# A change to a kernel

A Trainium2 kernel in raw Bass. Each change is traced through the code before it is run; then its result is given, and at the end why.

## The inputs

From the reference program:

~~~python
kernel_name = 'mk_seq_postln_d1_jaxref_r8_6379e1'
_drawn_inputs = setup_inputs
def setup_inputs(seed: int=0):
    np.random.seed(seed)
    _w = jnp.asarray
    def _L0_attn_setup():
        import jax, jax.numpy as jnp
        import numpy as np
        B, S, D_MODEL = (4, 256, 128)
        NUM_HEADS, HEAD_DIM = (16, 64)
        EPS = 1e-06
        key = jax.random.key(seed)
        ks = jax.random.split(key, 6)
        hd = NUM_HEADS * HEAD_DIM
        scale_in = 1.0 / np.sqrt(D_MODEL)
        scale_hd = 1.0 / np.sqrt(hd)
        return {'x': jax.random.normal(ks[0], (B, S, D_MODEL), dtype=jnp.float32), 'w_q': jax.random.normal(ks[1], (D_MODEL, hd), dtype=jnp.float32) * scale_in, 'w_k': jax.random.normal(ks[2], (D_MODEL, hd), dtype=jnp.float32) * scale_in, 'w_v': jax.random.normal(ks[3], (D_MODEL, hd), dtype=jnp.float32) * scale_in, 'w_proj': jax.random.normal(ks[4], (hd, D_MODEL), dtype=jnp.float32) * scale_hd, 'b_proj': jax.random.normal(ks[5], (D_MODEL,), dtype=jnp.float32) * 0.01, 'ln_gamma': jnp.ones((D_MODEL,), dtype=jnp.float32), 'ln_beta': jnp.zeros((D_MODEL,), dtype=jnp.float32)}
    _L0_attn_in = _L0_attn_setup()
    def _L0_ffn_setup():
        import jax, jax.numpy as jnp
        import numpy as np
        DIM = 128
        HIDDEN = 384
        SCALE = 1.0 / 127.0
        def _dequant(w_int, dtype):
            return w_int.astype(dtype) * jnp.asarray(SCALE, dtype)
        key = jax.random.key(seed)
        k_x, k_g, k_u, k_d = jax.random.split(key, 4)
        x = jax.random.normal(k_x, (4, 256, DIM), dtype=jnp.float32)
        w_gate = jax.random.randint(k_g, (HIDDEN, DIM), -127, 128, dtype=jnp.int32)
        w_up = jax.random.randint(k_u, (HIDDEN, DIM), -127, 128, dtype=jnp.int32)
        w_down = jax.random.randint(k_d, (DIM, HIDDEN), -127, 128, dtype=jnp.int32)
        return {'x': x, 'w_gate': w_gate, 'w_up': w_up, 'w_down': w_down}
    _L0_ffn_in = _L0_ffn_setup()
    _d = {'L0_attn_x': _L0_attn_in['x'], 'L0_attn_w_q': _L0_attn_in['w_q'], 'L0_attn_w_k': _L0_attn_in['w_k'], 'L0_attn_w_v': _L0_attn_in['w_v'], 'L0_attn_w_proj': _L0_attn_in['w_proj'], 'L0_attn_b_proj': _L0_attn_in['b_proj'], 'L0_attn_ln_gamma': _L0_attn_in['ln_gamma'], 'L0_attn_ln_beta': _L0_attn_in['ln_beta'], 'L0_ffn_w_gate': _L0_ffn_in['w_gate'], 'L0_ffn_w_up': _L0_ffn_in['w_up'], 'L0_ffn_w_down': _L0_ffn_in['w_down']}
    _x0 = _d['L0_attn_x']
    _d['L0_attn_x'] = jax.random.normal(jax.random.fold_in(jax.random.key(seed), 1), (4, 1024, 128), dtype=_x0.dtype)
    del _x0
    return _d
def setup_inputs(seed=0):
    import zlib
    import numpy as np
    out = dict(_drawn_inputs(seed))
    spreads = {'L0_attn_ln_gamma': (1.0, 0.2), 'L0_attn_ln_beta': (0.0, 0.1)}
    factors = {'L0_attn_b_proj': 6.191}
    for name, (base, spread) in spreads.items():
        noise = np.random.default_rng([zlib.crc32(name.encode()), seed]).standard_normal(out[name].shape)
        drawn = base * np.exp(spread * noise) if base else spread * noise
        out[name] = jnp.asarray(drawn.astype(out[name].dtype))
    for name, factor in factors.items():
        out[name] = (out[name] * factor).astype(out[name].dtype)
    return out
~~~

## The kernel

This version passes the check below. Parts that the changes do not touch are left out, as marked.

~~~python
from contextlib import ExitStack
import concourse.bass as bass
from concourse import mybir
F32 = mybir.dt.float32
F16 = mybir.dt.float16
I32 = mybir.dt.int32
ALU = mybir.AluOpType
ACT = mybir.ActivationFunctionType
AX_X = mybir.AxisListType.X
ROWS = (slice(0, 64), slice(64, 128))
def attention_ffn_program(nc, x, w_q, w_k, w_v, w_proj, b_proj, ln_gamma, ln_beta, w_gate, w_up, w_down, out):
    B, S, D = x.shape
    HD = w_q.shape[1]
    HIDDEN = w_gate.shape[0]
    DH = 64
    T = B * S
    TILES = T // 128
    KT = S // 128
    PB = HD // 128
    PAIRS = B * PB
    HB = HIDDEN // 128
    GROUP = 512
    GT = GROUP // 128
    GROUPS = T // GROUP
    STEPS = 2 * KT
    RING = KT
    ADDS = KT - 1
    W_SCALE = 64.0
    Q_SCALE = DH ** -0.5 / W_SCALE
    MAXJ = 2 * KT
    assert D == 128 and S == 1024 and DH * 2 == 128 and PB == 8
    with ExitStack() as ctx:
        def sb(name, shape, dt):
            return ctx.enter_context(nc.sbuf_tensor(name, shape, dt))
        def sem(name):
            return ctx.enter_context(nc.semaphore(name))
        x_tok = sb("x_tok", [128, T], F32)
        y_tok = sb("y_tok", [128, T], F32)
        x_split = sb("x_split", [128, B, 2, S], F16)
        w_split = sb("w_split", [128, PB, 6, 128], F16)
        x_slot = sb("x_slot", [128, 2, S], F16)
        w_slot = [sb(f"w_slot{s}", [128, 6, 128], F16) for s in range(2)]
        wp_slot = [sb(f"wp_slot{s}", [128, D], F32) for s in range(2)]
        q_hi = [sb(f"q_hi{s}", [128, S], F16) for s in range(2)]
        q_lo = [sb(f"q_lo{s}", [128, S], F16) for s in range(2)]
        k_hi = [sb(f"k_hi{s}", [128, S], F16) for s in range(2)]
        k_lo = [sb(f"k_lo{s}", [128, S], F16) for s in range(2)]
        m_tile = [sb(f"m_tile{s}", [128, S], F16) for s in range(2)]
        v_slot = [sb(f"v_slot{s}", [128, KT, 128], F32) for s in range(2)]
# ... lines 50 to 58 left out
        inv_dram = nc.dram_tensor("inv_dram", [2, S], F32)
# ... lines 60 to 69 left out
        wu_t = sb("wu_t", [128, HB, 128], F32)
        wd_t = sb("wd_t", [128, HB, 128], F32)
        stage = probs[:, :, :, :].rearrange("p r h n -> p (r h n)")
        w_stage = [stage[:, k * HD:(k + 1) * HD] for k in range(3)]
        ffn_int = [stage[:, 3 * HD + k * HIDDEN:3 * HD + (k + 1) * HIDDEN].bitcast(I32) for k in range(3)]
        ffn_f = [stage[:, 3 * HD + (3 + k) * HIDDEN:3 * HD + (4 + k) * HIDDEN] for k in range(3)]
        sil = stage[:, 0:HB * GROUP]
        h_buf = [stage[:, (1 + s) * HB * GROUP:(2 + s) * HB * GROUP] for s in range(2)]
        x1_buf = [a[0][:, :].bitcast(F32) for a in (q_hi, q_lo)]
        x1_t = [a[0][:, :].bitcast(F32) for a in (k_hi, k_lo)]
        spare = x_split[:, :, :, :].rearrange("p b l n -> p (b l n)").bitcast(F32)
        t_buf, r1_buf, r2_buf, out_buf = ([spare[:, (2 * k + s) * GROUP:(2 * k + s + 1) * GROUP] for s in range(2)]
                                          for k in range(4))
        parts = [[sb(f"parts{k}{s}", [128, GT, 6], F32) for s in range(2)] for k in range(3)]
        mean_var = [[sb(f"mean_var{k}{s}", [128, GT, 2], F32) for s in range(2)] for k in range(3)]
        rstd = [[sb(f"rstd{k}{s}", [128, GT], F32) for s in range(2)] for k in range(3)]
# ... lines 86 to 88 left out
        EPS = (1e-6, 1e-5, 1e-5)
        eps_tile = [sb(f"eps_tile{k}", [128, GT], F32) for k in range(3)]
        ps = ctx.enter_context(nc.psum_tensor("ps", [128, 4096], F32))
# ... lines 92 to 95 left out
        side = ps[:, 5 * 512:7 * 512]
        x_ps = [ps[:, b % 2 * S:(b % 2 + 1) * S] for b in range(B)]
        ffn_ps = [bank[k][:, 0:HIDDEN] for k in (4, 0, 2)]
        late = ps[:, 4 * 512:6 * 512]
        gate_ps = bank[0:2 * HB:2]
        up_ps = bank[1:2 * HB:2]
        down_ps, turn_ps = bank[6:8]
# ... lines 103 to 150 left out
        projected = sem("projected")
        y_added = sem("y_added")
# ... lines 153 to 163 left out
        x1_turned = sem("x1_turned")
        x1_t_kept = sem("x1_t_kept")
        gated = sem("gated")
        silu_done = sem("silu_done")
        h_ready = sem("h_ready")
        downed = sem("downed")
        r2_ready = sem("r2_ready")
        out_ready = sem("out_ready")
        out_free = [sem(f"out_free{s}") for s in range(2)]
        LAST = PAIRS - 1
        VISITS = {8: range(0, 8), 15: range(8, 16)}
        MAX_AHEAD = {0: 0, 1: 1, 2: 2, 4: 3, 5: 4, 6: 5, 7: 6, 8: 7, 9: 9, 10: 10, 11: 11, 13: 12, 14: 13, 15: 14}
        MAX_BEHIND = {8: 8, 15: 15}
        assert sorted([*MAX_AHEAD.values(), *MAX_BEHIND.values()]) == list(range(MAXJ))
        SPREAD_AT = 8
        TURN_BEFORE = 11
        RING_USERS = ["K", "O", "V", "S0", "S1", "S2", "S3", "S4", "S5", "S6", "S7", "S8", "SPREAD", "S9", "S10", "S11",
                      "S12", "S13", "S14", "S15"]
        def ring_of(user):
            return ring_ps[RING_USERS.index(user) % 2]
        def ring_before(user, absent):
            at = RING_USERS.index(user) - 2
            while at >= 0 and RING_USERS[at] in absent:
                at -= 2
            return RING_USERS[at] if at >= 0 else None
        def adds_to(step):
            return step // KT * ADDS + max(step % KT, 1)
        block = ctx.enter_context(nc.Block())
        class Pair:
            def __init__(self, eng, i, off):
                self.eng, self.i, self.off, self.kept = eng, i, off, {}
            def times(self, n, more=0):
                if isinstance(self.i, int):
                    return (2 * self.i + self.off) * n + more
                if n not in self.kept:
                    self.kept[n] = self.eng.snap(self.i * (2 * n))
                return self.kept[n] + (self.off * n + more)
            def second(self, n, more=0):
                if isinstance(self.i, int):
                    return (2 * self.i + self.off) // 2 * n + more
                key = ("half", n)
                if key not in self.kept:
                    self.kept[key] = self.eng.snap(self.i * n)
                return self.kept[key] + (self.off // 2 * n + more)
            def batch(self, n, more=0):
                if isinstance(self.i, int):
                    return (2 * self.i + self.off) // PB * n + more
                return self.eng.snap((self.i + self.off // 2) // (PB // 2) * n + more)
            def step(self, by):
                other = Pair(self.eng, self.i, self.off + by)
                other.kept = self.kept
                return other
            def batch_cols(self):
                if isinstance(self.i, int):
                    b = (2 * self.i + self.off) // PB
                    return slice(b * S, (b + 1) * S)
                return bass.ds(self.eng.snap((self.i + self.off // 2) // (PB // 2) * S), S)
            def cols(self):
                if isinstance(self.i, int):
                    g = 2 * self.i + self.off
                    return slice(g * GROUP, (g + 1) * GROUP)
                return bass.ds(self.times(GROUP), GROUP)
            @property
            def number(self):
                return 2 * self.i + self.off if isinstance(self.i, int) else None
            @property
            def begin(self):
                return isinstance(self.i, int) and 2 * self.i + self.off < 1
            @property
            def early(self):
                return isinstance(self.i, int) and 2 * self.i + self.off < 2
            @property
            def parity(self):
                return self.off % 2
        def over_pairs(eng, pair, last_pair):
            for k in range(3):
                pair(Pair(eng, k // 2, k % 2), k, False)
            with eng.Fori(1, (PAIRS - 2) // 2) as i:
                kept = {}
                for off in (1, 2):
                    this = Pair(eng, i, off)
                    this.kept = kept
                    pair(this, 2, False)
            last_pair(Pair(eng, LAST // 2, LAST % 2))
        def over_groups(eng, step):
            for number in range(GROUPS + 1):
                def has(k, number=number):
                    return 0 <= number + k < GROUPS
                step(Pair(eng, 0, number), has)
        def split_tiles(a):
            return a.rearrange("p (t d) -> p t d", d=D)
# ... lines 255 to 257 left out
        def _(sp):
# ... lines 259 to 269 left out
            def fetch_w(m):
                sp.dma_start(w_slot[m % 2][:, :, :], w_split[:, m % PB, :, :]).then_inc(w_here[m % 2], 16)
            def fetch_wp(m):
                if m >= 2:
                    sp.wait_ge(projected, m - 1)
                sp.dma_start(wp_slot[m % 2][:, :], w_proj[m % PB * 128:(m % PB + 1) * 128, :])\
                  .then_inc(wp_here[m % 2], 16)
            def fetch_sums(q):
                sp.wait_ge(sum_kept, q + 1)
                if q:
                    sp.wait_ge(inverted, q)
                for h in range(2):
                    sp.dma_start(sum_t[:, h, :], row_sum[64 * h:64 * h + 1, :].rearrange("a (p t) -> a p t", p=128))\
                      .then_inc(sum_t_here, 16)
            def spread_inverse(q):
                sp.wait_ge(inverted, q + 1)
                if q:
                    sp.wait_ge(inv_here, 32 * q)
                sp.dma_start(inv_dram.rearrange("h (p t) -> p h t", p=128), inv_t[:, :, :]).then_inc(inv_in_dram, 16)
                sp.wait_ge(inv_in_dram, 16 * (q + 1))
                if q:
                    sp.wait_ge(o_normed, q)
                for h in range(2):
                    sp.dma_start(row_inv[ROWS[h], :], inv_dram[h:h + 1, :].to_broadcast([64, S]))\
                      .then_inc(inv_here, 16)
            def place_max(n):
                sp.wait_ge(m_rows, n + 1)
                if n < 2:
                    sp.wait_ge(padded, 3)
                else:
                    sp.wait_ge(scores, STEPS * (n - 1))
                for h in range(2):
                    sp.dma_start(m_tile[n % 2][64 * h:64 * h + 1, :].rearrange("a (t n) -> a t n", n=128),
                                 max_rows[KT * h:KT * (h + 1), :]).then_inc(m_here[n % 2], 16)
            fetch_w(1)
            place_max(0)
            for p in range(PAIRS):
# ... lines 307 to 312 left out
                if n < LAST and n % PB == PB - 1:
# ... lines 314 to 316 left out
                    sp.wait_ge(v_proj, n + 1)
                    sp.dma_start(x_slot[:, :, :], x_split[:, (n + 1) // PB, :, :]).then_inc(x_here, 16)
                if p >= 1:
                    fetch_sums(p - 1)
# ... lines 321 to 334 left out
        def _(pool):
# ... lines 336 to 346 left out
            for b in range(B):
# ... lines 348 to 351 left out
                pool.tensor_tensor(y_tok[:, cols].rearrange("p (t d) -> p t d", d=D), tiles,
                                   b_all[:, :].unsqueeze(1).to_broadcast(over), ALU.add).then_inc(y_begun, 1)
                pool.wait_ge(x_turned, b + 1)
                pool.wait_ge(y_begun, 2 * b + 1)
                pool.tensor_tensor(tiles, tiles, beta_all[:, :].unsqueeze(1).to_broadcast(over), ALU.add)\
                    .then_inc(y_begun, 1)
            def pair(p, behind, last):
                g0, g1 = Pair(pool, 0, 0), Pair(pool, 0, 1)
                heads = slice(0, 1) if last else slice(0, 2)
                for c in range(2):
                    tot = prob_sum[p.parity][:, c, heads, :]
                    for kt in range(1, KT):
                        done = c * ADDS + kt
                        pool.wait_ge(exped, p.times(STEPS, c * KT + kt + 1))
                        if kt == 1 and behind == 2:
                            pool.wait_ge(sum_low, p.times(2, -2))
                        if kt == 1:
                            a = probs[:, 0, heads, :]
                        else:
                            pool.wait_ge(summed, p.times(2 * ADDS, done - 1))
                            a = tot
                        pool.tensor_tensor(tot, a, probs[:, kt, heads, :], ALU.add).then_inc(summed, 1)
                        if last and done == 7:
                            rstd_of(g0, 0, True)
                        if last and done == 8:
                            add_x(g0)
                        if last and done == 11:
                            rstd_of(g0, 1, False)
                            rstd_of(g1, 0, True)
                if last:
                    add_x(g1)
            def rstd_of(g, k, shifted):
                s = g.parity
                mean, var = mean_var[k][s][:, :, 0], mean_var[k][s][:, :, 1]
                pool.wait_ge(norm_stats[k], g.times(1, 1))
                pool.tensor_tensor(rstd[k][s][:, :], var, eps_tile[k][:, :], ALU.add).then_inc(eps_added[k], 1)
                if shifted:
                    pool.tensor_tensor(shift[k][s][:, :], zeros[:, :], mean, ALU.subtract)\
                        .then_inc(mean_negated[k], 1)
                pool.wait_ge(eps_added[k], g.times(1, 1))
                pool.tensor_tensor(rstd[k][s][:, :], rstd[k][s][:, :], minus_half[:, :], ALU.pow)\
                    .then_inc(rstd_done[k], 1)
                if shifted:
                    pool.wait_ge(mean_negated[k], g.times(1, 1))
                    pool.wait_ge(rstd_done[k], g.times(1, 1))
                    pool.tensor_tensor(shift[k][s][:, :], shift[k][s][:, :], rstd[k][s][:, :], ALU.mult)\
                        .then_inc(shift_done[k], 1)
            def add_x(g):
                s = g.parity
                pool.wait_ge(t_ready, g.times(1, 1))
                tiles = split_tiles(t_buf[s])
                pool.tensor_tensor(tiles, tiles, gamma_all[:, :].unsqueeze(1).to_broadcast([128, GT, D]), ALU.mult)\
                    .then_inc(gamma_done, 1)
                pool.wait_ge(gamma_done, g.times(1, 1))
                pool.tensor_tensor(r1_buf[s], t_buf[s], x_tok[:, g.cols()], ALU.add).then_inc(r1_ready, 1)
            def group(g, has):
                if has(1):
                    rstd_of(g.step(1), 1, False)
                if has(2):
                    rstd_of(g.step(2), 0, True)
                    add_x(g.step(2))
                if has(-1):
                    rstd_of(g.step(-1), 2, True)
# ... lines 415 to 418 left out
        def _(act):
# ... lines 420 to 428 left out
            def split_w(k):
                act.wait_ge(qkv_loaded[k], 16)
                act.activation(w_split[:, :, 2 * k, :], w_stage[k].rearrange("p (j n) -> p j n", n=128),
                               ACT.Copy, scale=W_SCALE).then_inc(w_high, 1)
            def split_x(b):
                act.wait_ge(x_turned, b + 1)
                act.activation(x_split[:, b, 0, :], x_ps[b], ACT.Copy).then_inc(x_high, 1)
            def keep_q(n):
                act.wait_ge(q_proj, n.times(1, 1))
                act.activation(q_hi[n.parity][:, :], side, ACT.Copy, scale=Q_SCALE).then_inc(q_high, 1)
            def keep_k(n, src, first=False):
                act.wait_ge(k_proj, n.times(1, 1))
                if not first:
                    act.wait_ge(scores, n.times(STEPS, -STEPS))
                act.activation(k_hi[n.parity][:, :], src, ACT.Copy, scale=1 / W_SCALE).then_inc(k_high, 1)
            def keep_v(n, src, first=False):
                act.wait_ge(v_proj, n.times(1, 1))
                if not first:
                    act.wait_ge(weighed, n.times(STEPS, -STEPS))
                act.activation(v_slot[n.parity][:, :, :], src.rearrange("p (t n) -> p t n", n=128), ACT.Copy,
                               scale=1 / W_SCALE).then_inc(v_kept, 1)
            def keep_max_rows(n, first=False):
                act.wait_ge(m_turned, n.times(1, 1))
                if not first:
                    before = n.step(-1)
                    act.wait_ge(m_here[before.parity], before.second(32, 32))
                act.activation(max_rows[:, :], side_bank[2][0:2 * KT, 0:128], ACT.Copy).then_inc(m_rows, 1)
# ... lines 456 to 468 left out
            def keep_o(q, c, first):
                act.wait_ge(weighed, q.times(STEPS, (c + 1) * KT))
                if not first and c == 0:
                    act.wait_ge(o_normed, q.times(1, -1))
                act.activation(o_raw[q.parity][:, c * GROUP:(c + 1) * GROUP], o_ps, ACT.Copy).then_inc(o_kept, 1)
            def split_sum(q, c, last=False):
                act.wait_ge(summed, q.times(2 * ADDS, (c + 1) * ADDS))
                if last:
                    act.wait_ge(summed_late, (c + 1) * ADDS)
                if not q.begin:
                    act.wait_ge(sum_spread, q.times(1))
                act.activation(sum_split[:, 0, c, :, :], prob_sum[q.parity][:, c, :, :], ACT.Copy).then_inc(sum_high, 1)
            def keep_sum(q, src, first):
                act.wait_ge(sum_spread, q.times(1, 1))
                if not first:
                    act.wait_ge(sum_t_here, q.times(32))
                act.activation(row_sum[:, :], src, ACT.Copy).then_inc(sum_kept, 1)
# ... lines 486 to 504 left out
            def pair(p, behind, last):
                n, q = p.step(1), p.step(-1)
                first = behind == 0
                if not last:
                    keep_k(n, ring_of("K"), first)
                    keep_q(n)
                    keep_v(n, ring_of("V"), first)
                for step in range(STEPS):
                    exp(p, step, first, last)
                    if step == 7 and behind:
                        split_sum(q, 0)
                        split_sum(q, 1)
                    if step == 8:
                        keep_o(p, 0, behind < 2)
                    if step == SPREAD_AT and behind:
                        keep_sum(q, ring_of("SPREAD"), behind == 1)
                    if step == 11 and last:
                        first_norm(Pair(act, 0, 0))
                if not last:
                    keep_max_rows(n)
                keep_o(p, 1, False)
            def apply(g, k, dst, src, done):
                s = g.parity
                act.wait_ge(shift_done[k], g.times(1, 1))
                for t in range(GT):
                    last = act.activation(dst[:, t, :], src[:, t, :], ACT.Identity, bias=shift[k][s][:, t:t + 1],
                                          scale=rstd[k][s][:, t:t + 1])
                last.then_inc(done, 1)
            def first_norm(g):
                if not g.early:
                    act.wait_ge(r1_ready, g.times(1, -1))
                apply(g, 0, split_tiles(t_buf[g.parity]), split_tiles(y_tok[:, g.cols()]), t_ready)
            def third_norm(g):
                s = g.parity
                act.wait_ge(out_free[s], g.second(16, 16))
                apply(g, 2, split_tiles(out_buf[s]), split_tiles(r2_buf[s]), out_ready)
            def turn_kept(g):
                act.wait_ge(x1_turned, g.times(1, 1))
                act.activation(x1_t[g.parity], turn_ps, ACT.Copy).then_inc(x1_t_kept, 1)
            def silu(g, j):
                act.wait_ge(gated, g.times(HB, j + 1))
                if not g.begin:
                    act.wait_ge(h_ready, g.times(HB, j + 1 - HB))
                act.activation(sil[:, j * GROUP:(j + 1) * GROUP], gate_ps[j], ACT.Silu).then_inc(silu_done, 1)
            def group(g, has):
                if has(0):
                    silu(g, 0)
                if g.number == 1:
                    split_sum(end, 0, True)
                    split_sum(end, 1, True)
                if g.number == 2:
                    keep_sum(end, late, False)
                if has(2):
                    first_norm(g.step(2))
                if has(0):
                    silu(g, 1)
                if has(1):
                    turn_kept(g.step(1))
                if has(0):
                    silu(g, 2)
                if has(-1):
                    third_norm(g.step(-1))
            over_pairs(act, pair, lambda p: pair(p, 2, True))
            end = Pair(act, LAST // 2, LAST % 2)
            turn_kept(Pair(act, 0, 0))
            first_norm(Pair(act, 0, 1))
            over_groups(act, group)
        @block.tensor
        def _(pe):
            pe.wait_ge(made, 4)
            def turn_x(b):
                pe.wait_ge(x_loaded[b], 16)
                if b >= 2:
                    pe.wait_ge(x_high, b - 1)
                    pe.wait_ge(x_low, b - 1)
                for t in range(KT):
                    cols = slice((b * KT + t) * D, (b * KT + t + 1) * D)
                    mm = pe.transpose(x_ps[b][:, t * 128:(t + 1) * 128], x_tok[:, cols], ident[:, :])
                mm.then_inc(x_turned, 1)
            def turn_ffn(k):
                for j in range(HB):
                    mm = pe.transpose(ffn_ps[k][:, j * 128:(j + 1) * 128], ffn_f[k][:, j * 128:(j + 1) * 128],
                                      ident[:, :])
                mm.then_inc(ffn_turned, 1)
            def project(w, x_hl, k, dst, done):
                for t, (wp, xp) in enumerate(((2 * k, 1), (2 * k + 1, 0), (2 * k, 0))):
                    for c in range(2):
                        mm = pe.matmul(dst[:, c * 512:(c + 1) * 512], w[:, wp, :], x_hl[:, xp, c * 512:(c + 1) * 512],
                                       start=t == 0, stop=t == 2)
                mm.then_inc(done, 1)
            def project_values(w, x_hl, dst):
                for t in range(KT):
                    for i, (wp, xp) in enumerate(((4, 1), (5, 0), (4, 0))):
                        mm = pe.matmul(dst[:, t * 128:(t + 1) * 128], x_hl[:, xp, t * 128:(t + 1) * 128],
                                       w[:, wp, :], start=i == 0, stop=i == 2)
                mm.then_inc(v_proj, 1)
            def ring_free(p, user, absent):
                n, q, r = p.step(1), p.step(-1), p.step(-2)
                before = ring_before(user, absent)
                if before is None:
                    if not p.begin:
                        pe.wait_ge(exped, p.times(STEPS, RING_USERS.index(user) % 2 - 1))
                elif before == "K":
                    pe.wait_ge(k_low, n.times(1, 1))
                elif before == "V":
                    pe.wait_ge(v_kept, n.times(1, 1))
                elif before == "SPREAD":
                    pe.wait_ge(sum_kept, q.times(1, 1))
                elif before == "O":
                    pe.wait_ge(y_added, r.times(1, 1))
                else:
                    pe.wait_ge(exped, p.times(STEPS, int(before[1:]) + 1))
            def project_q(n):
                pe.wait_ge(row_max, n.times(2 * MAXJ))
                project(w_slot[n.parity], x_slot, 0, side, q_proj)
# ... lines 620 to 632 left out
            def turn_max(n):
                pe.wait_ge(m_joined, n.times(1, 1))
                pe.matmul(side_bank[2][0:64, 0:128], max16[:, :], neg_ident[:, :], start=True, stop=True)\
                  .then_inc(m_turned, 1)
# ... lines 637 to 654 left out
            def weigh(p, step, first=False):
                c, kt = step // KT, step % KT
                pe.wait_ge(exped, p.times(STEPS, step + 1))
                if kt == 0 and c == 0:
                    pe.wait_ge(v_kept, p.times(1, 1))
                if kt == 0 and not (first and c == 0):
                    pe.wait_ge(o_kept, p.times(2, c))
                for h in range(2):
                    mm = pe.matmul(o_ps[ROWS[h], :], v_slot[p.parity][:, kt, ROWS[h]], probs[:, kt, h, :],
                                   start=kt == 0, stop=kt == KT - 1)
                mm.then_inc(weighed, 1)
            def spread_sum(q, dst):
                pe.wait_ge(sum_high, q.times(2, 2))
                pe.wait_ge(sum_low, q.times(2, 2))
                for c in range(2):
                    for part in (1, 0):
                        for h in range(2):
                            mm = pe.matmul(dst[ROWS[h], c * 512:(c + 1) * 512], ones[:, 0:64],
                                           sum_split[:, part, c, h, :], start=part == 1, stop=part == 0)
                mm.then_inc(sum_spread, 1)
            def project_o(q, dst):
                pe.wait_ge(o_normed, q.times(1, 1))
                pe.wait_ge(wp_here[q.parity], q.second(16, 16))
                for t in range(KT):
                    mm = pe.matmul(dst[:, t * D:(t + 1) * D], o_norm[:, t * 128:(t + 1) * 128],
                                   wp_slot[q.parity][:, :], start=True, stop=True)
                mm.then_inc(projected, 1)
# ... lines 682 to 714 left out
            def pair(p, behind, last):
                n, q, r = p.step(1), p.step(-1), p.step(-2)
                absent = (("K", "V") if last else ()) + (() if behind else ("SPREAD",)) + (() if behind == 2 else ("O",))
                if not last:
                    pe.wait_ge(w_here[n.parity], n.second(16, 16))
                    pe.wait_ge(x_here, n.batch(16, 16))
                    ring_free(p, "K", absent)
                    project(w_slot[n.parity], x_slot, 1, ring_of("K"), k_proj)
                    project_q(n)
                if behind == 2:
                    ring_free(p, "O", absent)
                    project_o(r, ring_of("O"))
                if not last:
                    ring_free(p, "V", absent)
                    project_values(w_slot[n.parity], x_slot, ring_of("V"))
                for step in range(STEPS):
                    if step in MAX_AHEAD and not last:
                        max_tiles(n, MAX_AHEAD[step])
                    score(p, step, absent)
                    if step in MAX_BEHIND and not last:
                        max_tiles(n, MAX_BEHIND[step])
                    for old in VISITS.get(step, ()):
                        if old == TURN_BEFORE and not last:
                            turn_max(n)
                        weigh(p, old, behind == 0)
                    if step == SPREAD_AT and behind:
                        ring_free(p, "SPREAD", absent)
                        spread_sum(q, ring_of("SPREAD"))
                if last:
                    project_o(q, side)
            over_pairs(pe, pair, lambda p: pair(p, 2, True))
            end = Pair(pe, LAST // 2, LAST % 2)
            def turn(g):
                pe.wait_ge(x1_ready, g.times(1, 1))
                if not g.begin:
                    pe.wait_ge(x1_t_kept, g.times(1))
                for t in range(GT):
                    mm = pe.transpose(turn_ps[:, t * 128:(t + 1) * 128], x1_buf[g.parity][:, t * D:(t + 1) * D],
                                      ident[:, :])
                mm.then_inc(x1_turned, 1)
            def gate_up(g, j):
                if j == 0:
                    pe.wait_ge(x1_t_kept, g.times(1, 1))
                if not g.begin:
                    pe.wait_ge(h_ready, g.times(HB, j + 1 - HB))
                for w_t, dst in ((wg_t, gate_ps), (wu_t, up_ps)):
                    mm = pe.matmul(dst[j], w_t[:, j, :], x1_t[g.parity], start=True, stop=True)
                mm.then_inc(gated, 1)
            def down(g):
                pe.wait_ge(h_ready, g.times(HB, HB))
                if not g.begin:
                    pe.wait_ge(r2_ready, g.times(1))
                for t in range(GT):
                    for j in range(HB):
                        mm = pe.matmul(down_ps[:, t * D:(t + 1) * D],
                                       h_buf[g.parity][:, j * GROUP + t * 128:j * GROUP + (t + 1) * 128],
                                       wd_t[:, j, :], start=j == 0, stop=j == HB - 1)
                mm.then_inc(downed, 1)
            def group(g, has):
                if has(0):
                    gate_up(g, 0)
                if g.number == 2:
                    pe.wait_ge(h_ready, g.times(HB))
                    spread_sum(end, late)
                if g.number == 4:
                    pe.wait_ge(h_ready, g.times(HB))
                    project_o(end, late)
                if has(-1):
                    down(g.step(-1))
                if has(0):
                    gate_up(g, 1)
                if has(1):
                    turn(g.step(1))
                if g.number == 0:
                    pe.wait_ge(o_kept, 2 * PAIRS)
                    pe.wait_ge(y_added, LAST)
                if g.number == 2:
                    pe.wait_ge(sum_kept, PAIRS)
                if g.number == 4:
                    pe.wait_ge(y_added, PAIRS)
                if has(0):
                    gate_up(g, 2)
            turn(Pair(pe, 0, 0))
            over_groups(pe, group)
        @block.vector
        def _(dve):
            for s in range(2):
                dve.memset(m_tile[s][:, :], 0.0).then_inc(padded, 1)
            dve.memset(max16[:, :], 0.0).then_inc(padded, 1)
            def split_w(k):
                dve.wait_ge(w_high, k + 1)
                dve.scalar_tensor_tensor(out=w_split[:, :, 2 * k + 1, :],
                                         in0=w_stage[k].rearrange("p (j n) -> p j n", n=128), scalar=W_SCALE,
                                         in1=w_split[:, :, 2 * k, :], op0=ALU.mult, op1=ALU.subtract)\
                   .then_inc(w_low, 1)
            def split_x(b):
                dve.wait_ge(x_high, b + 1)
                dve.tensor_tensor(x_split[:, b, 1, :], x_ps[b], x_split[:, b, 0, :], ALU.subtract).then_inc(x_low, 1)
            def part_q(n):
                dve.wait_ge(q_high, n.times(1, 1))
                dve.scalar_tensor_tensor(out=q_lo[n.parity][:, :], in0=side, scalar=Q_SCALE, in1=q_hi[n.parity][:, :],
                                         op0=ALU.mult, op1=ALU.subtract).then_inc(q_low, 1)
            def part_k(n, src):
                dve.wait_ge(k_high, n.times(1, 1))
                dve.scalar_tensor_tensor(out=k_lo[n.parity][:, :], in0=src, scalar=1 / W_SCALE,
                                         in1=k_hi[n.parity][:, :], op0=ALU.mult, op1=ALU.subtract).then_inc(k_low, 1)
            def max_tiles(n, m):
                dve.wait_ge(max_scores, n.times(MAXJ, m + 1))
                for h in range(2):
                    dve.tensor_reduce(tile_max[:, h * KT + m // 2, m % 2:m % 2 + 1], side_bank[(2 * m + h) % 3], AX_X,
                                      ALU.max).then_inc(row_max, 1)
            def join_max(n, first=False):
                dve.wait_ge(row_max, n.times(2 * MAXJ, 2 * MAXJ))
                if first:
                    dve.wait_ge(padded, 3)
                else:
                    dve.wait_ge(m_turned, n.times(1))
                dve.tensor_reduce(max16[:, 0:2 * KT], tile_max[:, :, :], AX_X, ALU.max).then_inc(m_joined, 1)
            def invert(q, first=False):
                dve.wait_ge(sum_t_here, q.times(32, 32))
                if not first:
                    dve.wait_ge(inv_in_dram, q.times(16))
                dve.reciprocal(inv_t[:, :, :], sum_t[:, :, :]).then_inc(inverted, 1)
            def split_sum(q, c):
                dve.wait_ge(sum_high, q.times(2, c + 1))
                dve.tensor_tensor(sum_split[:, 1, c, :, :], prob_sum[q.parity][:, c, :, :], sum_split[:, 0, c, :, :],
                                  ALU.subtract).then_inc(sum_low, 1)
            def norm_o(r, first=False):
                dve.wait_ge(inv_here, r.times(32, 32))
                dve.wait_ge(o_kept, r.times(2, 2))
                if not first:
                    dve.wait_ge(projected, r.times(1))
                dve.tensor_tensor(o_norm[:, :], o_raw[r.parity][:, :], row_inv[:, :], ALU.mult).then_inc(o_normed, 1)
            def add_y(q, src):
                dve.wait_ge(projected, q.times(1, 1))
                y = y_tok[:, q.batch_cols()]
                dve.tensor_tensor(y, src, y, ALU.add).then_inc(y_added, 1)
            start = Pair(dve, 0, 0)
            split_w(0)
# ... lines 854 to 864 left out
            dve.wait_ge(y_begun, 2 * B)
            def pair(p, behind, last):
                n, q, r = p.step(1), p.step(-1), p.step(-2)
                part_k(n, ring_of("K"))
                part_q(n)
                if behind == 2:
                    add_y(r, ring_of("O"))
                for m in range(MAXJ):
                    max_tiles(n, m)
                    if m == 8 and behind:
                        split_sum(q, 0)
                        split_sum(q, 1)
                    if m == 12 and behind:
                        invert(q, behind == 1)
                join_max(n)
                if behind:
                    norm_o(q, behind == 1)
            def last_pair(p):
                q, r = p.step(-1), p.step(-2)
                g0, g1 = Pair(dve, 0, 0), Pair(dve, 0, 1)
                add_y(r, ring_of("O"))
                for c in range(2):
                    tot = prob_sum[p.parity][:, c, 1:2, :]
                    for kt in range(1, KT):
                        done = c * ADDS + kt
                        dve.wait_ge(exped, p.times(STEPS, c * KT + kt + 1))
                        if kt == 1:
                            dve.wait_ge(sum_low, p.times(2, -2))
                            a = probs[:, 0, 1:2, :]
                        else:
                            dve.wait_ge(summed_late, done - 1)
                            a = tot
                        dve.tensor_tensor(tot, a, probs[:, kt, 1:2, :], ALU.add).then_inc(summed_late, 1)
                        if done == 6:
                            split_sum(q, 0)
                            split_sum(q, 1)
                        if done == 6:
                            dve.wait_ge(y_added, PAIRS - PB)
                            first_norm(g0)
                        if done == 9:
                            invert(q)
                        if done == 10:
                            second_stats(g0)
                        if done == 11:
                            first_norm(g1)
                        if done == 12:
                            second_apply(g0)
                norm_o(q)
                add_y(q, side)
            def stats_of(g, k, tiles):
                s = g.parity
                for t in range(GT):
                    dve.bn_stats(parts[k][s][:, t, :], tiles[:, t, :]).then_inc(norm_parts[k], 1)
                for t in range(GT):
                    if t == 0:
                        dve.wait_ge(norm_parts[k], g.times(GT, GT))
                        dve.sem_inc(parts_seen, 1)
                    last = dve.bn_aggr(mean_var[k][s][:, t, :], parts[k][s][:, t, :])
                last.then_inc(norm_stats[k], 1)
            def first_norm(g):
                stats_of(g, 0, split_tiles(y_tok[:, g.cols()]))
            def second_stats(g):
                dve.wait_ge(r1_ready, g.times(1, 1))
                stats_of(g, 1, split_tiles(r1_buf[g.parity]))
            def second_apply(g):
                s = g.parity
                dve.wait_ge(rstd_done[1], g.times(1, 1))
                if not g.early:
                    dve.wait_ge(x1_turned, g.times(1, -1))
                    dve.wait_ge(r2_ready, g.times(1, -1))
                for t in range(GT):
                    cols = slice(t * D, (t + 1) * D)
                    last = dve.tensor_scalar(x1_buf[s][:, cols], r1_buf[s][:, cols], mean_var[1][s][:, t, 0:1],
                                             rstd[1][s][:, t:t + 1], ALU.subtract, ALU.mult)
                last.then_inc(x1_ready, 1)
            def hidden(g, j):
                dve.wait_ge(silu_done, g.times(HB, j + 1))
                if not g.early:
                    dve.wait_ge(downed, g.times(1, -1))
                cols = slice(j * GROUP, (j + 1) * GROUP)
                dve.tensor_tensor(h_buf[g.parity][:, cols], up_ps[j], sil[:, cols], ALU.mult).then_inc(h_ready, 1)
            def add_x1(g):
                s = g.parity
                dve.wait_ge(downed, g.times(1, 1))
                if not g.early:
                    dve.wait_ge(out_ready, g.times(1, -1))
                dve.tensor_tensor(r2_buf[s], down_ps, x1_buf[s], ALU.add).then_inc(r2_ready, 1)
            def third_stats(g):
                dve.wait_ge(r2_ready, g.times(1, 1))
                stats_of(g, 2, split_tiles(r2_buf[g.parity]))
            end = Pair(dve, LAST // 2, LAST % 2)
            def group(g, has):
                if g.number == 4:
                    add_y(end, late)
                if has(1):
                    second_stats(g.step(1))
                if has(2):
                    first_norm(g.step(2))
                if has(0):
                    hidden(g, 0)
                if has(-1):
                    add_x1(g.step(-1))
                if has(1):
                    second_apply(g.step(1))
                if has(-1):
                    third_stats(g.step(-1))
                if has(0):
                    hidden(g, 1)
                if has(0):
                    hidden(g, 2)
                if g.number == 1:
                    split_sum(end, 0)
                    split_sum(end, 1)
                if g.number == 2:
                    invert(end)
                if g.number == 3:
                    norm_o(end)
            over_pairs(dve, pair, last_pair)
            over_groups(dve, group)
_INS = ['L0_attn_x', 'L0_attn_w_q', 'L0_attn_w_k', 'L0_attn_w_v', 'L0_attn_w_proj', 'L0_attn_b_proj',
        'L0_attn_ln_gamma', 'L0_attn_ln_beta', 'L0_ffn_w_gate', 'L0_ffn_w_up', 'L0_ffn_w_down']
_OUTS = [((4, 1024, 128), 'float32')]
def kernel(**inputs):
# ... lines 988 to 993 left out
    for name in _INS:
        a = _np.ascontiguousarray(inputs[name])
        arrays[f"in_{name}_dram"] = a
        args.append(nc.dram_tensor(f"in_{name}_dram", a.shape, _mybir.dt.from_np(a.dtype), kind="ExternalInput").ap())
    for i, (shape, dtype) in enumerate(_OUTS):
        dt = _mybir.dt.from_np(_np.dtype(dtype))
        args.append(nc.dram_tensor(f"out_{i}_dram", shape, dt, kind="ExternalOutput").ap())
# ... lines 1001 to 1004 left out
~~~

## The check

Each version is built for the chip and then run in the instruction-level simulator with its race detector on. The run must end, and the outputs must be finite and agree with the reference within bounds. A version can fail by a data race, a semaphore race, a deadlock, NaN or inf, wrong values, a read of memory that it has not written, or a refusal by the build. The simulator fills memory that was never written with NaN and refuses most reads of bytes that still belong to an earlier tile.

## Change 1, to the kernel above

~~~diff
--- before.py
+++ after.py
@@ -73,10 +73,13 @@
         w_stage = [stage[:, k * HD:(k + 1) * HD] for k in range(3)]
         ffn_int = [stage[:, 3 * HD + k * HIDDEN:3 * HD + (k + 1) * HIDDEN].bitcast(I32) for k in range(3)]
         ffn_f = [stage[:, 3 * HD + (3 + k) * HIDDEN:3 * HD + (4 + k) * HIDDEN] for k in range(3)]
-        sil = stage[:, 0:HB * GROUP]
-        h_buf = [stage[:, (1 + s) * HB * GROUP:(2 + s) * HB * GROUP] for s in range(2)]
-        x1_buf = [a[0][:, :].bitcast(F32) for a in (q_hi, q_lo)]
-        x1_t = [a[0][:, :].bitcast(F32) for a in (k_hi, k_lo)]
+        sil_a = v_slot[0][:, :, :].rearrange("p t n -> p (t n)")
+        sil_b = x_slot[:, :, :].rearrange("p l n -> p (l n)").bitcast(F32)
+        sil = [sil_a[:, 0:GROUP], sil_a[:, GROUP:2 * GROUP], sil_b[:, 0:GROUP]]
+        h_all = w_split[:, :, :, :].rearrange("p j k n -> p (j k n)").bitcast(F32)
+        h_buf = [h_all[:, s * HB * GROUP:(s + 1) * HB * GROUP] for s in range(2)]
+        x1_buf = [a[0][:, :].bitcast(F32) for a in (q_hi, q_lo, k_lo)]
+        x1_t = [a[0][:, :].bitcast(F32) for a in (k_hi, m_tile)]
         spare = x_split[:, :, :, :].rearrange("p b l n -> p (b l n)").bitcast(F32)
         t_buf, r1_buf, r2_buf, out_buf = ([spare[:, (2 * k + s) * GROUP:(2 * k + s + 1) * GROUP] for s in range(2)]
                                           for k in range(4))
@@ -358,6 +361,8 @@
             def pair(p, behind, last):
                 g0, g1 = Pair(pool, 0, 0), Pair(pool, 0, 1)
                 heads = slice(0, 1) if last else slice(0, 2)
+                if last:
+                    rstd_of(g0, 0, True)
                 for c in range(2):
                     tot = prob_sum[p.parity][:, c, heads, :]
                     for kt in range(1, KT):
@@ -371,15 +376,16 @@
                             pool.wait_ge(summed, p.times(2 * ADDS, done - 1))
                             a = tot
                         pool.tensor_tensor(tot, a, probs[:, kt, heads, :], ALU.add).then_inc(summed, 1)
+                        if last and done == 1:
+                            rstd_of(g1, 0, True)
                         if last and done == 7:
-                            rstd_of(g0, 0, True)
+                            add_x(g0)
                         if last and done == 8:
-                            add_x(g0)
-                        if last and done == 11:
+                            add_x(g1)
+                        if last and done == 10:
                             rstd_of(g0, 1, False)
-                            rstd_of(g1, 0, True)
                 if last:
-                    add_x(g1)
+                    rstd_of(g1, 1, False)
             def rstd_of(g, k, shifted):
                 s = g.parity
                 mean, var = mean_var[k][s][:, :, 0], mean_var[k][s][:, :, 1]
@@ -405,7 +411,7 @@
                 pool.wait_ge(gamma_done, g.times(1, 1))
                 pool.tensor_tensor(r1_buf[s], t_buf[s], x_tok[:, g.cols()], ALU.add).then_inc(r1_ready, 1)
             def group(g, has):
-                if has(1):
+                if has(1) and g.number != 0:
                     rstd_of(g.step(1), 1, False)
                 if has(2):
                     rstd_of(g.step(2), 0, True)
@@ -514,14 +520,17 @@
                     if step == 7 and behind:
                         split_sum(q, 0)
                         split_sum(q, 1)
+                    if step == 8 and last:
+                        first_norm(Pair(act, 0, 0))
+                        first_norm(Pair(act, 0, 1))
                     if step == 8:
                         keep_o(p, 0, behind < 2)
                     if step == SPREAD_AT and behind:
                         keep_sum(q, ring_of("SPREAD"), behind == 1)
-                    if step == 11 and last:
-                        first_norm(Pair(act, 0, 0))
                 if not last:
                     keep_max_rows(n)
+                if last:
+                    turn_kept(Pair(act, 0, 0))
                 keep_o(p, 1, False)
             def apply(g, k, dst, src, done):
                 s = g.parity
@@ -545,7 +554,7 @@
                 act.wait_ge(gated, g.times(HB, j + 1))
                 if not g.begin:
                     act.wait_ge(h_ready, g.times(HB, j + 1 - HB))
-                act.activation(sil[:, j * GROUP:(j + 1) * GROUP], gate_ps[j], ACT.Silu).then_inc(silu_done, 1)
+                act.activation(sil[j], gate_ps[j], ACT.Silu).then_inc(silu_done, 1)
             def group(g, has):
                 if has(0):
                     silu(g, 0)
@@ -566,8 +575,6 @@
                     third_norm(g.step(-1))
             over_pairs(act, pair, lambda p: pair(p, 2, True))
             end = Pair(act, LAST // 2, LAST % 2)
-            turn_kept(Pair(act, 0, 0))
-            first_norm(Pair(act, 0, 1))
             over_groups(act, group)
         @block.tensor
         def _(pe):
@@ -740,16 +747,13 @@
                     if step == SPREAD_AT and behind:
                         ring_free(p, "SPREAD", absent)
                         spread_sum(q, ring_of("SPREAD"))
-                if last:
-                    project_o(q, side)
-            over_pairs(pe, pair, lambda p: pair(p, 2, True))
             end = Pair(pe, LAST // 2, LAST % 2)
             def turn(g):
                 pe.wait_ge(x1_ready, g.times(1, 1))
                 if not g.begin:
                     pe.wait_ge(x1_t_kept, g.times(1))
                 for t in range(GT):
-                    mm = pe.transpose(turn_ps[:, t * 128:(t + 1) * 128], x1_buf[g.parity][:, t * D:(t + 1) * D],
+                    mm = pe.transpose(turn_ps[:, t * 128:(t + 1) * 128], x1_buf[g.number % 3][:, t * D:(t + 1) * D],
                                       ident[:, :])
                 mm.then_inc(x1_turned, 1)
             def gate_up(g, j):
@@ -794,7 +798,9 @@
                     pe.wait_ge(y_added, PAIRS)
                 if has(0):
                     gate_up(g, 2)
+            over_pairs(pe, pair, lambda p: pair(p, 2, True))
             turn(Pair(pe, 0, 0))
+            project_o(end.step(-1), side)
             over_groups(pe, group)
         @block.vector
         def _(dve):
@@ -883,6 +889,9 @@
                 q, r = p.step(-1), p.step(-2)
                 g0, g1 = Pair(dve, 0, 0), Pair(dve, 0, 1)
                 add_y(r, ring_of("O"))
+                dve.wait_ge(y_added, PAIRS - PB)
+                first_norm(g0)
+                first_norm(g1)
                 for c in range(2):
                     tot = prob_sum[p.parity][:, c, 1:2, :]
                     for kt in range(1, KT):
@@ -898,19 +907,15 @@
                         if done == 6:
                             split_sum(q, 0)
                             split_sum(q, 1)
-                        if done == 6:
-                            dve.wait_ge(y_added, PAIRS - PB)
-                            first_norm(g0)
-                        if done == 9:
+                        if done == 7:
+                            second_stats(g0)
+                        if done == 10:
                             invert(q)
-                        if done == 10:
-                            second_stats(g0)
-                        if done == 11:
-                            first_norm(g1)
+                            second_stats(g1)
                         if done == 12:
                             second_apply(g0)
-                norm_o(q)
-                add_y(q, side)
+                        if done == 13:
+                            norm_o(q)
             def stats_of(g, k, tiles):
                 s = g.parity
                 for t in range(GT):
@@ -929,12 +934,12 @@
             def second_apply(g):
                 s = g.parity
                 dve.wait_ge(rstd_done[1], g.times(1, 1))
-                if not g.early:
-                    dve.wait_ge(x1_turned, g.times(1, -1))
-                    dve.wait_ge(r2_ready, g.times(1, -1))
+                if g.number >= 3:
+                    dve.wait_ge(x1_turned, g.times(1, -2))
+                    dve.wait_ge(r2_ready, g.times(1, -2))
                 for t in range(GT):
                     cols = slice(t * D, (t + 1) * D)
-                    last = dve.tensor_scalar(x1_buf[s][:, cols], r1_buf[s][:, cols], mean_var[1][s][:, t, 0:1],
+                    last = dve.tensor_scalar(x1_buf[g.number % 3][:, cols], r1_buf[s][:, cols], mean_var[1][s][:, t, 0:1],
                                              rstd[1][s][:, t:t + 1], ALU.subtract, ALU.mult)
                 last.then_inc(x1_ready, 1)
             def hidden(g, j):
@@ -942,30 +947,34 @@
                 if not g.early:
                     dve.wait_ge(downed, g.times(1, -1))
                 cols = slice(j * GROUP, (j + 1) * GROUP)
-                dve.tensor_tensor(h_buf[g.parity][:, cols], up_ps[j], sil[:, cols], ALU.mult).then_inc(h_ready, 1)
+                dve.tensor_tensor(h_buf[g.parity][:, cols], up_ps[j], sil[j], ALU.mult).then_inc(h_ready, 1)
             def add_x1(g):
                 s = g.parity
                 dve.wait_ge(downed, g.times(1, 1))
                 if not g.early:
                     dve.wait_ge(out_ready, g.times(1, -1))
-                dve.tensor_tensor(r2_buf[s], down_ps, x1_buf[s], ALU.add).then_inc(r2_ready, 1)
+                dve.tensor_tensor(r2_buf[s], down_ps, x1_buf[g.number % 3], ALU.add).then_inc(r2_ready, 1)
             def third_stats(g):
                 dve.wait_ge(r2_ready, g.times(1, 1))
                 stats_of(g, 2, split_tiles(r2_buf[g.parity]))
             end = Pair(dve, LAST // 2, LAST % 2)
             def group(g, has):
-                if g.number == 4:
-                    add_y(end, late)
-                if has(1):
+                if has(1) and g.number != 0:
                     second_stats(g.step(1))
-                if has(2):
+                if has(2) and g.number != 4:
                     first_norm(g.step(2))
                 if has(0):
                     hidden(g, 0)
+                if g.number == 0:
+                    add_y(end.step(-1), side)
+                if g.number == 4:
+                    add_y(end, late)
+                    dve.wait_ge(y_added, PAIRS)
+                    first_norm(g.step(2))
+                if has(1):
+                    second_apply(g.step(1))
                 if has(-1):
                     add_x1(g.step(-1))
-                if has(1):
-                    second_apply(g.step(1))
                 if has(-1):
                     third_stats(g.step(-1))
                 if has(0):
~~~

### Trace

1. The hunks in order.
- Buffers: `sil` becomes three views (two of `v_slot[0]`, one of `x_slot`). `h_buf` moves to `w_split`. `x1_buf` becomes `q_hi[0]`, `q_lo[0]`, `k_lo[0]`. `x1_t` becomes `k_hi[0]`, `m_tile[0]`.
- Pool, last pair: `rstd_of(g0,0)` first, `rstd_of(g1,0)` after add 1, `add_x(g0)` after 7, `add_x(g1)` after 8, `rstd_of(g0,1)` after 10, `rstd_of(g1,1)` at the end. Group 0 skips `rstd_of(1,1)`.
- ACT: both `first_norm` calls at step 8; `turn_kept(0)` before `keep_o(31,1)`; `sil[j]`.
- PE: `project_o(30, side)` now follows `turn(0)`; `x1_buf` is indexed `% 3`.
- DVE, last pair: `first_norm` of 0 and 1 at the start, `second_stats` at 7 and 10, `invert` at 10, `norm_o` at 13. Groups: `add_y(30, side)` in group 0, `second_apply` before `add_x1`, `first_norm(6)` after `add_y(end)`, and `g.number >= 3` waits.

2. Sizes. PAIRS=32, LAST=31, GROUPS=8, GT=4, HB=3, GROUP=512. `v_slot[0]` has 8*128=1024 F32 columns, two groups. `x_slot` has 2*1024 F16, or 1024 F32; 512 are used. `w_split` has 8*6*128=6144 F16, or 3072 F32, exactly 2*3*512. Each `x1_buf` and `x1_t` tile has 1024 F16, or 512 F32. No tile is added. All are SBUF operands. Sizes fit.

3. Is an earlier reader of these bytes still live? Pair 31 has parity 1, so the slot-0 tiles were last read in pair 30. `weigh(p, ...)` runs wholly within pair p (visits 0..7 and 8..15), and ACT's `keep_o` waits `weighed`, so `v_slot[0]` is dead before `silu(0,0)`. `x_slot` is last read by `project_values` for 31; ACT waited on `v_proj` in `keep_v`. Its refill needs `n < LAST and n % PB == PB - 1`, so the last is long past. `w_split` is read by `fetch_w`; PE waits `w_here` for 30 and 31 before projecting, and `gated` then `silu_done` carry that order to DVE. The caller of `fetch_w` in the SP loop is left out. For `m_tile[0]`, a `place_max(32)` would wait `m_rows` at 33, which 32 `keep_max_rows` calls never reach, and the earlier version ended; so none is issued. Reads of `k_lo[0]`, `k_hi[0]` and `m_tile[0]` by `score` are partly left out, but slot-0 scores of pair 30 precede `exped` 496, on which PE itself waits.

4. Can the start of pair 31 stall? Pool waits `norm_stats[0]` 1 before its first add. DVE first does `add_y(29)`, which needs `projected` 30. PE issues `project_o(29)` before any score of pair 31; it needs `o_normed` 30 (end of DVE's pair 30) and, through `ring_free` with no earlier user, `exped` 496. None needs Pool's pair 31. `y_added` is then 30, past the wait for 24, and groups 0 and 1 are in batch 0, complete at 8. So both `first_norm` calls run.

5. Middle of the last pair.
- Pool add 1 waits `exped` 498, then `rstd_of(g1,0)` finds `norm_stats[0]` 2. `shift_done[0]` reaches 2 without anything later from ACT.
- ACT step 7 runs `split_sum(30)`; step 8 exp (waits partly left out, with `adds_to(0)` = 1 as the sum count for reusing slot 0) is followed by the two norms and `t_ready` 2.
- Pool add 7, then `add_x(g0)` needs `t_ready` 1. DVE add 7 then waits `r1_ready` 1. Does exp 8 need DVE past 7? By `adds_to`, steps 8..15 need at most 7 adds. No cycle.
- `split_sum(30)` on DVE stays at add 6, before the new stop, so PE's `spread_sum(30)` at step 8 gets `sum_low` 62 and ACT's `keep_sum` proceeds.

6. Rest of the last pair. Pool add 8 needs exp 9, then `add_x(g1)`. DVE add 10 does `invert(30)` on `sum_t_here` 992, which follows `sum_kept` 31, then `second_stats(g1)` on `r1_ready` 2. Pool after add 10 has `norm_stats[1]` 1 from DVE's add 7. DVE add 12 takes `rstd_done[1]` 1. Add 13 does `norm_o(30)`: `o_kept` 62, `projected` 30, `inv_here` 992. SP's `spread_inverse` needs `inverted` 31 and `o_normed` 30, both earlier; the SP loop lines around it are left out. Pool's last `rstd_of(g1,1)` needs `norm_stats[1]` 2 from add 10. All close.

7. PE and ACT at the boundary. ACT holds `keep_o(31,1)` behind `turn_kept(0)`. Does PE need that `o_kept` before `turn(0)`? `weigh` step 8 waits 62+1=63, supplied by `keep_o(31,0)`; 64 is not awaited until group 0. `turn(0)` waits `x1_ready` 1, from DVE add 12. So ACT proceeds. `project_o(30)` then waits `o_normed` 31 and `wp_here[0]` 15*16+16=256, with parity 0 and batch 30//8=3 as before.

8. PSUM. `turn(0)` writes bank 7, last used for the maxima of pair 31, consumed before scores of 31. `project_o(30)` fills banks 5 and 6. `gate_up(0,0)` and `gate_up(0,1)` use 0,1 and 2,3, after all `exped` 512. Could `gate_up(0,2)` overwrite bank 5 before `add_y(30)` reads it? It follows `pe.wait_ge(y_added, LAST)`: 30 plus this call is 31. Bank 6 is next written by `down(0)`, after `h_ready` 3, whose last increment is issued after `add_y(30)` on DVE. The Trainium skill makes colliding bank accesses an error; these waits keep them apart.

9. Group 0 progress. DVE `hidden(0,0)` needs `silu_done` 1 from `gate_up(0,0)`, which needs only `x1_t_kept` 1. Then `add_y(30)` finds `projected` 31 already issued ahead of it. `second_apply(1)` follows, so PE's `turn(1)` gets `x1_ready` 2.

10. Three-slot rotation. Group 3 overwrites slot 0: `x1_turned` >= 1 and `r2_ready` >= 1 cover the transpose and `add_x1(0)`. Group 7 writes slot 1, waits 5 and 5, which cover group 4. Does moving `second_apply(g+1)` ahead of `add_x1(g-1)` wait on itself? It needs `r2_ready` g-1, from `add_x1(g-2)` one group earlier. Slots (g+1)%3 and (g-1)%3 differ. PE `x1_t` reuse: `turn(g)` is issued after `gate_up(g-2,2)`, and matmuls complete in program order by the Trainium skill's TensorE page, so `turn_kept(g)` cannot overtake that read.

11. Is `r1_buf[0]` rewritten by `add_x(2)` while `second_apply(0)` reads? `add_x(2)` needs `t_ready` 3, through `shift_done[0]` 3 and `norm_stats[0]` 3, from `first_norm(2)`, issued after `second_apply(0)`. For slot 1, `first_norm(3)` is in group 1, after `second_apply(1)` in group 0. `rstd[0][s]` is rewritten after `add_x` saw `t_ready` 1 and 2.

12. Group 4. PE `project_o(end)` waits `h_ready` 12, `o_normed` 32 from group 3, and precedes `down(3)`. DVE `hidden(4,0)` needs `downed` 3 only. `add_y(end)` makes 32, then `first_norm(6)` reads the last batch behind its own wait. ACT does `silu(4,0)` before waiting on that norm. Group 8 only drains group 7.

13. No fault found. The riskiest new access is `second_apply` writing the third-slot rotation ahead of `add_x1`, closed by `dve.wait_ge(r2_ready, g.times(1, -2))`; next is `side` in group 0, closed by `y_added` at LAST. The unseen SP calls leave a small doubt. The forecast is a pass.

Verdict before the run: it passes the check (chance of passing: 88 in 100).

### Result

The version passed the check. It also gave the right result on a Trainium2 chip.

## Why change 1 passed

A near version failed with a data race:

~~~text
RaceCondition: Single-core race (core 0)
READ(y_tok) without proper synchronization with prior op WRITE(y_tok) which is DVE instruction #1460, but this READ is only synchronized with DVE instructions through #1454.
Prior Instruction I-5368 : DVE TensorTensor wait:S[projected]>=32 out=[dt.float32@y_tok_set+3072:[[4096, 128], [1, 1024]]] in=[dt.float32@ps_set+2048:[[4096, 128], [1, 1024]], dt.float32@y_tok_set+3072:[[4096, 128], [1, 1024]]] op=AluOpType.add  update:S[y_added]++1
Current Instruction I-5369 : DVE BNStats out=[dt.float32@parts00_set:[[24, 128], [1, 6]]] in=[dt.float32@y_tok_set+3072:[[4096, 128], [1, 128]]]  update:S[norm_parts0]++1
~~~

From that version to this one:

~~~diff
--- before.py
+++ after.py
@@ -890,4 +890,5 @@
                 g0, g1 = Pair(dve, 0, 0), Pair(dve, 0, 1)
                 add_y(r, ring_of("O"))
+                dve.wait_ge(y_added, PAIRS - PB)
                 first_norm(g0)
                 first_norm(g1)
@@ -969,4 +970,5 @@
                 if g.number == 4:
                     add_y(end, late)
+                    dve.wait_ge(y_added, PAIRS)
                     first_norm(g.step(2))
                 if has(1):
~~~

The easiest place to break is group 4 on DVE. There `add_y(end, late)` updates columns 3072 to 4095 of `y_tok`, and `first_norm(g.step(2))` now follows directly, reading from 6*512 = 3072. `dve.wait_ge(y_added, PAIRS)` holds the read until all 32 additions are complete.

The near version lacks that line. Its message names exactly this pair: I-5368, the TensorTensor waiting `projected` >= 32, and I-5369, the BNStats reading `y_tok_set+3072`, synchronized only through #1454. The other missing wait, before `first_norm(g0)`, is not what the message names: that code comes earlier in the program.

The deciding rule is on the VectorE skill page and in the message: issue order on DVE does not make a read after write safe; a semaphore wait does. In the original kernel `second_stats(g.step(1))` stood between the two. Its instructions and its `norm_parts` wait, met by a later DVE instruction, likely supplied the order. Change 1 moved `add_y` next to its reader and so needed a wait of its own.

The other moved reuse is held too: the `r2_ready` and `x1_turned` waits at `g.times(1, -2)` guard the three `x1_buf` slots, and `y_added` >= LAST guards bank 5. The near version's effect on a chip was not run.

The trace in hindsight. The forecast was right. Step 12 decided it: `first_norm(6)` "reads the last batch behind its own wait", the very wait the near version lacks. Step 13 ranked the `x1_buf` rotation as the riskiest access and `side` next. Both hold, but the near version broke at the `y_tok` read, which that ranking left out.

One false step: 12, "needs `downed` 3 only". `hidden(4,0)` also waits `silu_done` at 4*3+1 = 13. ACT issues `silu(4,0)` first in its group, so the conclusion stands.

Steps 3, 5 and 6 rested partly on left-out lines (the SP loop, `exp`, `score`); step 8 also on the unprinted placing of `side_bank` and the score ring. The pass settles those doubts for the simulator, and the reported chip run gave the right result.

To carry over. When a change moves a VectorE write directly in front of a VectorE read of the same bytes, check that a semaphore wait covers the write, since the instructions and waits that used to lie between them may have been the only ordering.
